# A change to a kernel

A Trainium2 kernel in raw Bass. Each change is traced through the code before it is run; then its result is given, and at the end why.

## The inputs

From the reference program:

~~~python
kernel_name = 'mk_vit_tower_d1_tok_img256_r4_248e32'
~~~

The reference program's inputs, by name, type and shape:

~~~text
x: float32 [32, 64, 64, 64]
L0_tok_ln_q_w: float32 [64]
L0_tok_ln_q_b: float32 [64]
L0_tok_Wq: float32 [64, 64]
L0_tok_ln_kv_w: float32 [64]
L0_tok_ln_kv_b: float32 [64]
L0_tok_Wkv: float32 [128, 64]
L0_tok_proj_w: float32 [64, 64]
L0_tok_proj_b: float32 [64]
L0_attn_Wx: float32 [64, 128]
L0_attn_bx: float32 [128]
L0_attn_Wbc: float32 [64, 256]
L0_attn_bbc: float32 [256]
L0_attn_Wd: float32 [64, 128]
L0_attn_bd: float32 [128]
L0_attn_Wy: float32 [128, 64]
L0_attn_by: float32 [64]
L0_ffn_w1s: float32 [255, 64]
L0_ffn_b1s: float32 [255]
L0_ffn_w2s: float32 [255, 64, 64]
L0_ffn_b2s: float32 [255, 64]
~~~

## The kernel

This version passes the check below. Parts that the changes do not touch are left out, as marked.

~~~python
import numpy as np
import concourse.bass as bass
from concourse import mybir
from contextlib import ExitStack
F32 = mybir.dt.float32
F32R = mybir.dt.float32r
ALU = mybir.AluOpType
ACT = mybir.ActivationFunctionType
AX = mybir.AxisListType
P = 128
B, C, HW = 32, 64, 64
S = 4
# ... lines 13 to 18 left out
TILES = B // 2
CH = 512
# ... lines 21 to 27 left out
def front(nc, ctx, banks, x):
    f = {}
    for slot, parts in ((1, (("w_p", (4, N_ST), F32), ("w_d", (2, N_ST), F32), ("w_y", (C,), F32), ("b_p", (5,), F32), ("top_d", (1,), F32), ("top", (1,), F32),
                             ("eps", (1,), F32), ("part_above", (2,), F32), ("xn2", (2, TOK), F32), ("mag", (2 * TOK,), F32), ("decay", (2, 2 * TOK), F32),
                             ("om", (2, 2 * TOK), F32))),
                        (2, (("w1", (256,), F32), ("b1", (256,), F32), ("b1_rest", (256,), F32), ("b1_part", (2, 256), BF16),
                             ("b1_sum", (256,), BF16), ("sq2", (TOK,), F32), ("r2", (TOK,), F32), ("drive", (2 * TOK,), F32), ("states", (2 * TOK,), F32),
                             ("y", (2 * TOK,), F32))),
                        (0, (("lg", (2, 8, 256), F32),))):
        at = 0
        for name, shape, dt in parts:
# ... lines 39 to 49 left out
    f["proj"] = banks.enter_context(nc.psum_tensor("s_proj", [P, 2, CH], F32))
# ... lines 51 to 57 left out
def half(b):
    return slice(C * b, C * b + C)
def tokenizer(nc, ctx, A, h1, avg, cen, x, f):
    def sb(name, shape, dt=F32):
        return ctx.enter_context(nc.sbuf_tensor(name, shape, dt))
    def bank(name):
        return ctx.enter_context(nc.psum_tensor(name, [P, CH], F32))
    def sem(name):
        return ctx.enter_context(nc.semaphore(name))
# ... lines 67 to 109 left out
    EPS_SET, AVERAGE, PARTS, FOLDED = 1, 2, 5, 6
# ... lines 111 to 123 left out
    block = ctx.enter_context(nc.Block(no_gpsimd_drain=True))
# ... lines 125 to 133 left out
    def _(pool):
        g = nc.gpsimd
        n = [0]
        def step(ins):
            ins.then_inc(masks, 1)
            n[0] += 1
            pool.wait_ge(masks, n[0])
        def band(view, fill_outside, lo_base, lo_pat, lo_mul, hi_base, hi_pat, hi_mul):
            step(g.affine_select(out=view, in_=view, compare_op=ALU.is_ge, fill=fill_outside, base=lo_base,
                                 pattern=lo_pat, channel_multiplier=lo_mul))
            step(g.affine_select(out=view, in_=view, compare_op=ALU.is_ge, fill=fill_outside, base=hi_base,
                                 pattern=hi_pat, channel_multiplier=hi_mul))
# ... lines 146 to 150 left out
        step(g.affine_select(out=cen[:, :], in_=cen[:, :], compare_op=ALU.not_equal, fill=1.0, base=0,
                             pattern=[[-1, P]], channel_multiplier=1))
# ... lines 153 to 209 left out
    b_p2, b_d, b_l2 = f["proj"], f["bank_delta"], f["bank_ln2"]
# ... lines 211 to 467 left out
    def _(v):
        d = nc.vector
        def slot(n):
# ... lines 471 to 525 left out
        def shift_scores(t):
# ... lines 527 to 529 left out
            for h in range(2):
                d.tensor_tensor(hs(b_s, h), hs(b_s, h), hb(mx, h), ALU.subtract).then_inc(done["scores_shifted"], 1)
# ... lines 532 to 537 left out
        def scale_exps(t):
# ... lines 539 to 541 left out
            d.tensor_tensor(b_s[:, :], b_s[:, :], rkv[:, :], ALU.mult).then_inc(done["exps_scaled"], 1)
# ... lines 543 to 547 left out
        def weigh(t):
# ... lines 549 to 554 left out
            for h in range(2):
                d.tensor_tensor(hs(a_sb, h), hs(b_s, h), hb(rc, h), ALU.mult).then_inc(done["weights"], 1)
        def q_var(t):
# ... lines 558 to 560 left out
            d.scalar_tensor_tensor(rq[:, :], rq[:, :], -1.0, b_x[:, TOK:2 * TOK], ALU.mult, ALU.add).then_inc(done["q_var"], 1)
        def q_scale(t):
# ... lines 563 to 568 left out
            d.tensor_tensor(qs[:, :], b_x[:, 0:TOK], rq[:, :], ALU.mult).then_inc(done["q_scaled"], 1)
# ... lines 570 to 576 left out
        def zero_front():
# ... lines 578 to 582 left out
            d.memset(f["top"][:, :], DELTA_TOP).then_inc(zeroed, 1)
            d.memset(f["w1"][:, NODES:256], 0.0).then_inc(zeroed, 1)
        def delta_limit():
            v.wait_ge(f["is_loaded"], FRONT_LOADS)
            d.tensor_scalar(f["top_d"][:, :], f["b_p"][:, 3:4], -1.0, DELTA_TOP, ALU.mult, ALU.add).then_inc(f["is_negated"], 1)
        def bias_parts():
            b1, rest, part, above, total, parts = (f[n] for n in "b1 b1_rest b1_part part_above b1_sum is_parts".split())
# ... lines 590 to 592 left out
            d.scalar_tensor_tensor(rest[:, :], part[:, 0, :], above[:, 0:1], b1[:, :], ALU.mult, ALU.add).then_inc(parts, 1)
            v.wait_ge(parts, 2)
            d.tensor_copy(part[:, 1, :], rest[:, :]).then_inc(parts, 1)
            v.wait_ge(parts, 3)
            d.scalar_tensor_tensor(rest[:, :], part[:, 1, :], above[:, 1:2], rest[:, :], ALU.mult, ALU.add).then_inc(parts, 1)
            v.wait_ge(parts, 4)
            d.tensor_copy(total[:, :], rest[:, :]).then_inc(parts, 1)
        def normalise_first(i):
            v.wait_ge(f["is_rstd2"], i + 1)
            d.tensor_tensor(f["xn2"][:, i, :], b_l2[:, 0:TOK], f["r2"][:, :], ALU.mult).then_inc(f["is_norm2"], 1)
        def scan_first():
# ... lines 604 to 606 left out
            d.scalar_tensor_tensor(two(om[:, 0, :]), b_p2[:, :, 0:TOK], b_p[:, 1:2], two(om[:, 0, :]), ALU.add, ALU.mult).then_inc(f["is_gated"], 1)
            v.wait_ge(f["is_gated"], 1)
            d.scalar_tensor_tensor(two(drive[:, :]), b_p2[:, :, TOK:2 * TOK], b_p[:, 0:1], two(om[:, 0, :]), ALU.add, ALU.mult).then_inc(f["is_driven"], 1)
            v.wait_ge(f["is_driven"], 1)
            v.wait_ge(f["is_decayed"], 1)
            for b in range(2):
                s = slice(TOK * b, TOK * b + TOK)
                d.tensor_tensor_scan(states[:, s], decay[:, 0, s], drive[:, s], 0.0, ALU.mult, ALU.add).then_inc(f["is_scanned"], 1)
            v.wait_ge(f["is_scanned"], 2)
            v.wait_ge(f["is_proj_c"], 1)
            d.scalar_tensor_tensor(two(y[:, :]), b_p2[:, :, 0:TOK], b_p[:, 2:3], two(states[:, :]), ALU.add, ALU.mult).then_inc(f["is_gated_y"], 1)
        for t in range(TILES + 4):
            first = t == TILES + 2
# ... lines 620 to 657 left out
    def _(pe):
        mm = nc.tensor.matmul
# ... lines 660 to 771 left out
        def centre_first(i):
# ... lines 773 to 777 left out
            mm(b_l2[:, 0:TOK], cen[:, :], h1[:, TOK * i:TOK * i + TOK], start=True, stop=True).then_inc(f["is_centred2"], 1)
        def variance_first(i):
            pe.wait_ge(f["is_squared2"], i + 1)
            mm(b_l2[:, TOK:2 * TOK], avg[:, :], f["sq2"][:, :], start=True, stop=True).then_inc(f["is_var2"], 1)
# ... lines 782 to 854 left out
I32 = mybir.dt.int32
U32 = mybir.dt.uint32
NODES = 255
LEVELS = 8
NT = TILES * 4
ROW = 144
UNITS = 12
GRP = 32
BLK = 128
TOKENS = B * TOK
# ... lines 865 to 878 stand in the diff
        return ctx.enter_context(nc.semaphore("r_" + name))
    w_p, w_d, w_y, b_p, top_d, top, w1, b1_sum, eps = (f[n] for n in "w_p w_d w_y b_p top_d top w1 b1_sum eps".split())
    sq2, r2, xn2, mag, drive, states, y, decay, om, lg = (f[n] for n in "sq2 r2 xn2 mag drive states y decay om lg".split())
    sq3, r3 = (sb(n, [P, TOK]) for n in ("sq3", "r3"))
    xn3, h2 = (sb(n, [P, 2, TOK]) for n in ("xn3", "h2"))
    pay = sb("pay", [P, 2, QC, ROW])
    bits = sb("bits", [P, 2, LEVELS - 1, QC])
    pw = sb("pw", [P, 2, QC, 2])
    right, left = (sb(n, [P, QC]) for n in ("right", "left"))
    grp = sb("grp", [P, QC])
# ... lines 889 to 891 left out
    base = sb("base", [P, 2, GRP])
    rank, slot, slot_i = sb("rank", [P, QC, GRP]), sb("slot", [P, QC]), sb("slot_i", [P, 2, QC], I32)
    fill = sb("fill", [P, ROW])
    ones, block_no, row_at = sb("ones", [GRP, LATE]), sb("block_no", [GRP, LATE]), sb("row_at", [1, EARLY])
    upto, next_less = sb("upto", [GRP, GRP]), sb("next_less", [GRP, GRP])
    count, count_i = sb("count", [1, GRP]), sb("count_i", [GRP, 1], I32)
    full, used, rest, blocks, block_end, free_blocks, lead, lead_step = (sb(n, [GRP, 1]) for n in
        ("full", "used", "rest", "blocks", "block_end", "free_blocks", "lead", "lead_step"))
    ended = sb("ended", [GRP, LATE])
    at_block, lead_row = sb("at_block", [1, LATE]), sb("lead_row", [1, LATE])
    def bank(name, n=1):
        return banks.enter_context(nc.psum_tensor("s_" + name, [P, n, CH], F32))
    b_p2, b_d, b_l2, b_g = f["proj"], f["bank_delta"], f["bank_ln2"], bank("logits", 2)
    b_l3, b_t = (bank(n)[:, 0, :] for n in ("ln3", "turn"))
    consts, filled, table, wt_ready = (sem(n) for n in "consts filled table wt_ready".split())
    parts, centred2, squared2, var2, ln2, rstd2, norm2, proj_bx, proj_c, proj_d = (f["is_" + n] for n in
        "parts centred2 squared2 var2 ln2 rstd2 norm2 proj_bx proj_c proj_d".split())
    below_top, exp_delta, softplus, decayed, one_minus, gated, driven, scanned, gated_y = (f["is_" + n] for n in
        "below_top exp_delta softplus decayed one_minus gated driven scanned gated_y".split())
    centred3, squared3, var3, ln3, rstd3, norm3 = (sem(n + "3") for n in "centred squared var ln rstd norm".split())
    y_out, h2_ready = sem("y_out"), sem("h2_ready")
    h_rows, h_kept, x_rows, x_kept, logits, logits_kept = (sem(n) for n in "h_rows h_kept x_rows x_kept logits logits_kept".split())
    chosen, magnitudes, grouped, hot_ready, ranked, ranks_used, rank_hot, slotted, slots_ready, weights, steps, tables_ready = (sem(n) for n in
        "chosen magnitudes grouped hot_ready ranked ranks_used rank_hot slotted slots_ready weights steps tables_ready".split())
    table_part, table_sum = sem("table_part"), sem("table_sum")
    COUNTED, FLOORED, LEADS, ENDED = (1, 5), (2, 6), 7, (4, 10)
# ... lines 918 to 924 stand in the diff
    table_loads, late = [0], {}
    @block.sync
    def _(sp):
        n = 0
        def ld(dst, src):
            nonlocal n
            sp.dma_start(dst, src).then_inc(table, 16)
            n += 16
        sp.wait_ge(consts, CONST_ALL)
        spare = rows_d[SPARE * BLK:SPARE * BLK + BLK, :]
        sp.dma_start(spare, fill[:, :]).then_inc(filled, 16)
        sp.wait_ge(filled, 16)
        heads = rows_d[0:SPARE * BLK, :].rearrange("(g r) c -> g (r c)", g=GRP)
        pads = spare[0:BLK - 1, :].rearrange("(o r) c -> o (r c)", o=1)
        sp.dma_start(heads[:, 0:(BLK - 1) * ROW], pads.broadcast_to([GRP, (BLK - 1) * ROW])).then_inc(filled, 16)
        w2 = A["w2T"]
        for l in range(6):
            k, side = l // 2, l % 2
            n0, cn = 2 ** l - 1, 2 ** l
            if l == 5:
                ld(wt[half(side), :, k + 1, :], w2[:, n0:n0 + cn, :])
                continue
            r = GRP // cn
            for v in range(cn):
                ld(wt[half(side), v * r:(v + 1) * r, k + 1, :], w2[:, n0 + v:n0 + v + 1, :].broadcast_to([C, r, C]))
        for side in range(2):
            ld(wt[half(side), :, 4, :], w2[:, 63:127, :].rearrange("d (g u) o -> d g u o", u=2)[:, :, side, :])
# ... lines 952 to 969 stand in the diff
    def _(pool):
        g = nc.gpsimd
        n = [0]
        def step(ins):
            ins.then_inc(consts, 1)
            n[0] += 1
            pool.wait_ge(consts, n[0])
        step(g.memset(ident[:, :], 0.0))
        step(g.affine_select(out=ident[:, :], in_=ident[:, :], compare_op=ALU.not_equal, fill=1.0, base=0, pattern=[[-1, P]], channel_multiplier=1))
        step(g.memset(hot[:, QC, :], 0.0))
        step(g.iota(group_no[:, :], pattern=[[1, GRP]], base=0, channel_multiplier=0, allow_small_or_imprecise_dtypes=True))
        step(g.iota(region[:, :], pattern=[[REG * BLK, GRP]], base=BLK - 1, channel_multiplier=0, allow_small_or_imprecise_dtypes=True))
        step(g.iota(base[:, 0, :], pattern=[[REG * BLK, GRP]], base=BLK - 1, channel_multiplier=0, allow_small_or_imprecise_dtypes=True))
        step(g.memset(tri[:, :], 1.0))
        step(g.affine_select(out=tri[:, :], in_=tri[:, :], compare_op=ALU.is_ge, fill=0.0, base=-1, pattern=[[1, P]], channel_multiplier=-1))
# ... lines 985 to 992 stand in the diff
        step(g.memset(upto[:, :], 1.0))
        step(g.affine_select(out=upto[:, :], in_=upto[:, :], compare_op=ALU.is_ge, fill=0.0, base=0, pattern=[[1, GRP]], channel_multiplier=-1))
# ... lines 995 to 1000 stand in the diff
        def done(ins):
            ins.then_inc(weights, 1)
            m[0] += 1
            return ins
        def path_weights(c):
            if not live(c):
                return
            q = c % 2
            pool.wait_ge(magnitudes, 2 * c + 2)
            if c > 1:
                pool.wait_ge(scattered[c % 2], 16 * QC * (c // 2))
            u = lambda k: pay[:, q, :, P0 + 6 + k]
            done(g.iota(pay[:, q, :, ID0:ID0 + 1].bitcast(I32), pattern=[[P, QC], [0, 1]], base=P * QC * c, channel_multiplier=1))
            done(g.tensor_tensor(u(1), pw[:, q, :, 0], bits[:, q, 5, :], ALU.mult))
            done(g.tensor_tensor(right[:, :], pw[:, q, :, 1], bits[:, q, 5, :], ALU.mult))
            pool.wait_ge(weights, m[0])
            done(g.tensor_tensor(u(0), pw[:, q, :, 0], u(1), ALU.subtract))
            done(g.tensor_tensor(left[:, :], pw[:, q, :, 1], right[:, :], ALU.subtract))
            done(g.tensor_tensor(u(5), right[:, :], bits[:, q, 6, :], ALU.mult))
            pool.wait_ge(weights, m[0])
            done(g.tensor_tensor(u(4), right[:, :], u(5), ALU.subtract))
            done(g.tensor_tensor(u(3), left[:, :], bits[:, q, 6, :], ALU.mult))
# ... lines 1023 to 1025 left out
        def scatter(c, k):
            if not live(c):
                return
            if k == 0:
                pool.wait_ge(slots_ready, c + 1)
                pool.wait_ge(h_kept, 2 * c + 2)
                pool.wait_ge(x_kept, 2 * c + 2)
            if c < EARLY_CHUNKS - 1:
                if k == 1:
                    pool.wait_ge(decayed, 2 * (c + 2) + 2)
                if k == 2:
                    pool.wait_ge(x_kept, 2 * (c + 1) + 1)
# ... lines 1038 to 1045 left out
            g.indirect_dma_start(rows_d, bass.IndirectOffsetOnAxis(ap=slot_i[:, c % 2, k:k + 1], axis=0), pay[:, c % 2, k, :], None).then_inc(scattered[c % 2], 16)
# ... lines 1047 to 1054 left out
    def _(act):
        a = nc.scalar
        def square2(c, k):
# ... lines 1058 to 1063 left out
            a.activation(sq2[:, :], b_l2[:, 0:TOK], ACT.Square).then_inc(squared2, 1)
        def log_var2(c, k):
# ... lines 1066 to 1071 left out
            a.activation(r2[:, :], b_l2[:, TOK:2 * TOK], ACT.Ln, bias=eps[:, :]).then_inc(ln2, 1)
# ... lines 1073 to 1077 left out
        def delta_kept(c, k):
# ... lines 1079 to 1084 left out
            a.activation(mag[:, :], b_d[:, :], ACT.Relu, scale=-1.0, bias=top_d[:, :]).then_inc(below_top, 1)
        def delta_exp(c, k):
# ... lines 1087 to 1089 left out
            a.activation(mag[:, :], mag[:, :], ACT.Exp, scale=-1.0, bias=top[:, :]).then_inc(exp_delta, 1)
# ... lines 1091 to 1111 left out
        def residual(c, k):
# ... lines 1113 to 1119 left out
            a.activation(h2[:, i % 2, :], b_p2[:, 0, TOK:2 * TOK], ACT.Identity, bias=b_p[:, 4:5]).then_inc(h2_ready, 1)
        def square3(c, k):
# ... lines 1122 to 1127 left out
            a.activation(sq3[:, :], b_l3[:, 0:TOK], ACT.Square).then_inc(squared3, 1)
        def log_var3(c, k):
# ... lines 1130 to 1135 left out
            a.activation(r3[:, :], b_l3[:, TOK:2 * TOK], ACT.Ln, bias=eps[:, :]).then_inc(ln3, 1)
# ... lines 1137 to 1143 left out
        def keep_h(c, k):
# ... lines 1145 to 1147 left out
            if c > 1:
                act.wait_ge(scattered[c % 2], 16 * QC * (c // 2))
            a.activation(turned_rows(c, k, H0), b_t[:, 0:TOK].rearrange("p (f b c) -> p f b c", f=2, b=2), ACT.Copy).then_inc(h_kept, 1)
        def keep_x(c, k):
# ... lines 1152 to 1154 left out
            if c > 1:
                act.wait_ge(scattered[c % 2], 16 * QC * (c // 2))
            a.activation(turned_rows(c, k, X0), b_t[:, 0:TOK].rearrange("p (f b c) -> p f b c", f=2, b=2), ACT.Copy).then_inc(x_kept, 1)
        def keep_logits(c, k, b):
# ... lines 1159 to 1164 left out
            a.activation(lg[:, c % 2, n:n + 2, :], b_g[:, b, :].rearrange("p (f n) -> p f n", f=2), ACT.Copy).then_inc(logits_kept, 1)
        def path_mags(c):
# ... lines 1167 to 1170 left out
            if c > 1:
                act.wait_ge(scattered[c % 2], 16 * QC * (c // 2))
# ... lines 1173 to 1212 left out
    def _(v):
        d = nc.vector
        two = lambda a: a.rearrange("p (b t) -> p b t", b=2)
        def normalise2(c, k):
# ... lines 1217 to 1223 left out
            d.tensor_tensor(xn2[:, i % 2, :], b_l2[:, 0:TOK], r2[:, :], ALU.mult).then_inc(norm2, 1)
        def gate(c, k):
# ... lines 1226 to 1230 left out
            d.scalar_tensor_tensor(two(om[:, i % 2, :]), b_p2[:, :, 0:TOK], b_p[:, 1:2], two(om[:, i % 2, :]), ALU.add, ALU.mult).then_inc(gated, 1)
        def drive_in(c, k):
# ... lines 1233 to 1236 left out
            d.scalar_tensor_tensor(two(drive[:, :]), b_p2[:, :, TOK:2 * TOK], b_p[:, 0:1], two(om[:, i % 2, :]), ALU.add, ALU.mult).then_inc(driven, 1)
        def scan(c, k):
# ... lines 1239 to 1243 left out
            for b in range(2):
                s = slice(TOK * b, TOK * b + TOK)
                d.tensor_tensor_scan(states[:, s], decay[:, i % 2, s], drive[:, s], 0.0, ALU.mult, ALU.add).then_inc(scanned, 1)
        def gate_y(c, k):
# ... lines 1248 to 1254 left out
            d.scalar_tensor_tensor(two(y[:, :]), b_p2[:, :, 0:TOK], b_p[:, 2:3], two(states[:, :]), ALU.add, ALU.mult).then_inc(gated_y, 1)
        def normalise3(c, k):
# ... lines 1257 to 1263 left out
            d.tensor_tensor(xn3[:, i % 2, :], b_l3[:, 0:TOK], r3[:, :], ALU.mult).then_inc(norm3, 1)
        def level(c, l):
            q, s = c % 2, 2 ** (LEVELS - 1 - l) - 1
            if l < 5:
                d.tensor_scalar(bits[:, q, l, :], lg[:, q, :, l], 0.0, float(2 ** (4 - l)), ALU.is_gt, ALU.mult).then_inc(chosen, 1)
# ... lines 1269 to 1286 left out
        def one_hot(c):
# ... lines 1288 to 1292 left out
            if c == 0:
                v.wait_ge(consts, CONST_ROUTE)
            else:
                v.wait_ge(ranked, c)
            d.tensor_tensor(hot[:, 0:QC, :], grp[:, :].rearrange("p (n o) -> p n o", o=1).broadcast_to([P, QC, GRP]),
                            group_no[:, :].rearrange("p (o g) -> p o g", o=1).broadcast_to([P, QC, GRP]), ALU.is_equal).then_inc(hot_ready, 1)
        def slots(c):
# ... lines 1300 to 1303 left out
            d.tensor_tensor(rank[:, :, :], b_t[:, 0:QC * GRP].rearrange("p (n g) -> p n g", g=GRP),
                            base[:, q, :].rearrange("p (o g) -> p o g", o=1).broadcast_to([P, QC, GRP]), ALU.add).then_inc(ranks_used, 1)
            d.tensor_tensor(base[:, 1 - q, :], b_t[:, QC * GRP:(QC + 1) * GRP], base[:, q, :], ALU.add).then_inc(ranks_used, 1)
            v.wait_ge(ranks_used, 2 * c + 2)
            d.tensor_tensor(rank[:, :, :], rank[:, :, :], hot[:, 0:QC, :], ALU.mult).then_inc(rank_hot, 1)
            v.wait_ge(rank_hot, c + 1)
            if c > 1:
                v.wait_ge(scattered[c % 2], 16 * QC * (c // 2))
            d.tensor_reduce(slot[:, :], rank[:, :, :], AX.X, ALU.add).then_inc(slotted, 1)
            v.wait_ge(slotted, c + 1)
            d.tensor_copy(slot_i[:, q, :], slot[:, :]).then_inc(slots_ready, 1)
        n = [0]
        def step(ins):
            ins.then_inc(steps, 1)
            n[0] += 1
            v.wait_ge(steps, n[0])
        def count_rows():
            d.tensor_tensor(count[:, :], base[0:1, 0, :], region[0:1, :], ALU.subtract).then_inc(table_part, 1)
# ... lines 1322 to 1326 left out
        def ends_early():
            v.wait_ge(table_part, FLOORED[0])
            d.tensor_scalar(free_blocks[:, :], full[:, :], -1.0, float(REG), ALU.mult, ALU.add).then_inc(table_part, 1)
            v.wait_ge(table_sum, SUMMED[0])
            step(d.tensor_copy(block_end[:, :], b_d[0:GRP, ENDS]))
            d.tensor_scalar(ended[:, 0:EARLY], block_no[:, 0:EARLY], block_end[:, :], None, ALU.is_ge).then_inc(table_part, 1)
# ... lines 1333 to 1335 left out
        def table_early():
            v.wait_ge(table_sum, ROWS_READY[0])
            d.tensor_copy(gid[0:1, 0:EARLY], b_d[0:1, 288:288 + EARLY]).then_inc(tables_ready, 1)
            d.scalar_tensor_tensor(row0[0:1, 0:EARLY], b_d[0:1, 320:320 + EARLY], float(BLK), row_at[:, :], ALU.mult, ALU.add).then_inc(tables_ready, 1)
# ... lines 1340 to 1348 left out
        def ends_late():
            v.wait_ge(table_sum, ROWS_READY[0])
            d.tensor_scalar(free_blocks[:, :], blocks[:, :], -1.0, float(REG), ALU.mult, ALU.add).then_inc(table_part, 1)
# ... lines 1352 to 1354 left out
            d.tensor_copy(lead_step[:, :], b_t[0:GRP, LEAD]).then_inc(table_part, 1)
        def table_late():
            v.wait_ge(table_sum, ROWS_READY[1])
            d.tensor_scalar(gid[0:1, EARLY:NBLK], b_t[0:1, 0:LATE], float(GRP - 1), None, ALU.min).then_inc(tables_ready, 1)
# ... lines 1359 to 1361 left out
            d.scalar_tensor_tensor(row0[0:1, EARLY:NBLK], at_block[:, :], float(BLK), lead_row[:, :], ALU.mult, ALU.add).then_inc(tables_ready, 1)
# ... lines 1363 to 1394 left out
    def _(pe):
        mm = nc.tensor.matmul
        def centre2(c, k):
# ... lines 1398 to 1402 left out
            mm(b_l2[:, 0:TOK], cen[:, :], h1[:, TOK * i:TOK * i + TOK], start=True, stop=True).then_inc(centred2, 1)
        def spread2(c, k):
# ... lines 1405 to 1407 left out
            mm(b_l2[:, TOK:2 * TOK], avg[:, :], sq2[:, :], start=True, stop=True).then_inc(var2, 1)
# ... lines 1409 to 1437 left out
        def project_y(c, k):
# ... lines 1439 to 1441 left out
            if 2 * c + k == 0:
                pe.wait_ge(consts, CONST_LN)
# ... lines 1444 to 1446 left out
            mm(b_p2[:, 0, TOK:2 * TOK], ident[:, :], h1[:, TOK * i:TOK * i + TOK], start=False, stop=True).then_inc(y_out, 1)
        def turn_h(c, k):
# ... lines 1449 to 1452 left out
            if i == 0:
                pe.wait_ge(consts, CONST_LN)
            if k == 1:
                pe.wait_ge(x_kept, i)
# ... lines 1457 to 1470 left out
        def centre3(c, k):
# ... lines 1472 to 1477 left out
            mm(b_l3[:, 0:TOK], cen[:, :], h2[:, i % 2, :], start=True, stop=True).then_inc(centred3, 1)
        def spread3(c, k):
# ... lines 1480 to 1482 left out
            mm(b_l3[:, TOK:2 * TOK], avg[:, :], sq3[:, :], start=True, stop=True).then_inc(var3, 1)
        def score(c, k):
# ... lines 1485 to 1490 left out
            else:
                pe.wait_ge(parts, 5)
                pe.wait_ge(consts, CONST_ROUTE)
# ... lines 1494 to 1499 left out
        def ranks(c):
            if not live(c):
                return
            pe.wait_ge(hot_ready, c + 1)
            pe.wait_ge(x_kept, 2 * c + 2)
            flat = hot[:, :, :].rearrange("p n g -> p (n g)")
            n = (QC + 1) * GRP
            mm(b_t[:, 0:n], tri[:, :], flat, start=True, stop=False)
            for s in range(1, QC + 1):
                j = mm(b_t[:, GRP * s:n], one[:, :], flat[:, 0:n - GRP * s], start=False, stop=s == QC)
            j.then_inc(ranked, 1)
        def turn_count(last, bank):
            pe.wait_ge(table_part, COUNTED[last])
            if not last:
                pe.wait_ge(consts, CONST_TABLE)
                pe.wait_ge(below_top, 2 * CHN)
            else:
                pe.wait_ge(slots_ready, CHN)
            mm(bank[0:GRP, COUNT], count[:, :], ones[0:1, 0:1], start=True, stop=True).then_inc(table_sum, 1)
        def sum_early():
            pe.wait_ge(table_part, FLOORED[0])
            mm(b_d[0:GRP, ENDS], upto[:, :], full[:, :], start=True, stop=True).then_inc(table_sum, 1)
        def rows_early():
            pe.wait_ge(table_part, ENDED[0])
            mm(b_d[0:1, 288:288 + EARLY], ones[:, 0:1], ended[:, 0:EARLY], start=True, stop=True)
            mm(b_d[0:1, 320:320 + EARLY], free_blocks[:, :], ended[:, 0:EARLY], start=True, stop=True).then_inc(table_sum, 1)
        def sum_late():
            pe.wait_ge(table_part, LEADS)
            mm(b_t[0:GRP, ENDS], upto[:, :], blocks[:, :], start=True, stop=True)
            mm(b_t[0:GRP, LEAD], next_less[:, :], lead[:, :], start=True, stop=True).then_inc(table_sum, 1)
        def rows_late():
# ... lines 1531 to 1534 left out
            mm(b_t[0:1, 2 * LATE:3 * LATE], lead[0:1, 0:1], ones[0:1, :], start=False, stop=True).then_inc(table_sum, 1)
# ... lines 1536 to 1539 left out
        for t in range(2, CHN + 3):
# ... lines 1541 to 1543 left out
            if early:
                turn_count(0, b_d)
            turn_h(t - 3, 1)
            project_c(t - 2, 1)
            spread2(t - 1, 1)
            turn_x(t - 3, 1)
            project_y(t - 2, 1)
            score(t - 2, 0)
            if early:
                sum_early()
            centre3(t - 2, 1)
            project_bx(t - 1, 0)
            centre2(t, 0)
            spread3(t - 2, 1)
# ... lines 1558 to 1564 stand in the diff
            project_y(t - 1, 0)
            turn_h(t - 2, 0)
            project_d(t, 0)
# ... lines 1568 to 1609 stand in the diff
        with eng.Fori(PEELED, TURNS - ahead) as k:
            for j in range(TURN):
                step(k, j)
        for m in range(PAIRS - TURN * ahead, PAIRS + skew):
            step(m // TURN, m % TURN)
    @block.sync
    def _(sp):
# ... lines 1617 to 1623 stand in the diff
        sp.wait_ge(tables_ready, 2)
        for q in range(2):
            sp.wait_ge(scattered[q], 16 * QC * EARLY_CHUNKS // 2)
        for i in range(ROWS):
            load(0, i)
        sp.wait_ge(tables_ready, 4)
        for q in range(2):
            sp.wait_ge(scattered[q], 8 * NT)
        with sp.Fori(1, TURNS) as k:
            for i in range(ROWS):
                load(k, i)
# ... lines 1635 to 1658 stand in the diff
                q = k if j >= 3 else k - 1
                if due(q):
                    v.wait_ge(written[i], 16 * q)
                    v.wait_ge(written[i + 1], 16 * q)
                d.tensor_tensor(orow[:, i:i + 2, :], rb[:, 0:P].rearrange("p (b c) -> p b c", b=2), rows[:, i:i + 2, H0:H0 + C], ALU.add).then_inc(back_kept, 1)
            if there(m - 2):
# ... lines 1665 to 1689 stand in the diff
                n = (j + 1) % TURN
                q = k if j + 1 < TURN else k + 1
# ... lines 1692 to 1778 stand in the diff
            i = b % ROWS
            pool.wait_ge(rows_in[i], 16 * (b // ROWS + 1))
# ... lines 1781 to 1787 stand in the diff
                                         bounds_check=TOKENS - 1, oob_is_err=False).then_inc(written[i], 16)
        for i in range(ROWS):
            pool.wait_ge(written[i], 16 * TURNS)
def program(nc, A, out):
    rows_d = nc.dram_tensor("rows_by_group", ((SPARE + 1) * BLK, ROW), F32, kind="Internal").ap()
    with ExitStack() as top:
        h1, avg, cen = (top.enter_context(nc.sbuf_tensor(n, [P, w], F32)) for n, w in (("h1", TILES * TOK), ("avg", P), ("cen", P)))
        x = top.enter_context(nc.sbuf_tensor("x_px", [P, NX, PIX], F32))
        banks = ExitStack()
# ... lines 1797 to 1808 stand in the diff
        return [node]
    return [node] + preorder(2 * node + 1, level + 1) + preorder(2 * node + 2, level + 1)
_INS = ["x", "L0_attn_Wy", "L0_attn_by", "L0_ffn_b2s"]
def kernel(**inputs):
    import concourse.bacc as bacc
    from concourse.bass_utils import run_bass_kernel_spmd
    arrays = {n: np.ascontiguousarray(inputs[n]) for n in _INS}
    order = preorder()
    tok_weights = np.concatenate([np.asarray(inputs["L0_tok_" + n]) for n in ("Wq", "Wkv", "proj_w")]).T
    tok_vectors = np.stack([np.asarray(inputs["L0_tok_" + n]) for n in ("ln_q_w", "ln_q_b", "ln_kv_w", "ln_kv_b", "proj_b")], axis=1)
    arrays["tok_in"] = np.tile(np.concatenate([tok_weights, tok_vectors], axis=1), (2, 1))
# ... lines 1820 to 1825 left out
    A = {n: nc.dram_tensor("in_" + n, a.shape, mybir.dt.from_np(a.dtype), kind="ExternalInput").ap() for n, a in arrays.items()}
    out = nc.dram_tensor("out", (TOKENS, C), F32, kind="ExternalOutput").ap()
    program(nc, A, out)
    r = run_bass_kernel_spmd(nc, [{"in_" + n: a for n, a in arrays.items()}], core_ids=[0])
    return r.results[0]["out"].reshape(B, TOK, C)
~~~

## The check

Each version is built for the chip and then run in the instruction-level simulator with its race detector on. The run must end, and the outputs must be finite and agree with the reference within bounds. A version can fail by a data race, a semaphore race, a deadlock, NaN or inf, wrong values, a read of memory that it has not written, or a refusal by the build. The simulator fills memory that was never written with NaN and refuses most reads of bytes that still belong to an earlier tile. The race detector takes semaphore waits and drains, with what follows from them, as order. Queue order serves between TensorE's matmuls and transposes, except in the row-tile case below; on another engine it does not order a compute instruction's write after an earlier compute instruction's read, whatever the distance. It also counts as data races, when nothing orders them, two engines on one PSUM bank and 32-partition quadrant, reads included; two matmuls from different row tiles of one tiling mode into one bank and quadrant; and two Pool instructions in which different Q7 cores both read or both write the same 16 partitions, the cores being counted from each operand's start partition. A wait on an engine's compute instruction covers its earlier compute instructions. Most reads of SBUF or PSUM bytes last written under another tensor's name are refused, padding included.

## Change 1, to the kernel above

~~~diff
--- before.py
+++ after.py
@@ -865,14 +865,15 @@
 NBLK = (TOKENS + GRP * (BLK - 1)) // BLK
 NBLK += -NBLK % 8
 X0, P0, H0, ID0 = 0, 64, 76, 140
-KT, BIAS_EVEN, BIAS_ODD, PATH0 = 6, 0, 7, 96
+KT, PATH0 = 6, 96
+PARTS, PART_STEP, PATH_COLS = 3, 48, 144
 REG = TOKENS // BLK + 1
 SPARE = GRP * REG
 CHN, QC = TILES // 2, 8
 EARLY_CHUNKS = CHN - 2
 EARLY = 16
 LATE = NBLK - EARLY
-def scan_and_route(nc, ctx, banks, A, h1, avg, cen, f, wt, gid, row0, ident, rows_d):
+def scan_and_route(nc, ctx, banks, A, h1, avg, cen, f, wt, gid, row0, ident, mixing, rows_d):
     def sb(name, shape, dt=F32):
         return ctx.enter_context(nc.sbuf_tensor("r_" + name, shape, dt))
     def sem(name):
@@ -918,7 +919,7 @@
     COLUMN, SUMMED, ROWS_READY = (1, 4), (2, 5), (3, 6)
     scattered = [sem(f"scattered{q}") for q in range(2)]
     block = ctx.enter_context(nc.Block(no_gpsimd_drain=True))
-    CONST_LN, CONST_ROUTE, CONST_ALL, CONST_TABLE = 2, 9, 13, 21
+    CONST_LN, CONST_ROUTE, CONST_ALL, CONST_TABLE, CONST_MIX = 2, 9, 12, 20, 26
     COUNT, ENDS, LEAD = (slice(448 + i, 449 + i) for i in range(3))
     def live(c):
         return 0 <= c < CHN
@@ -952,18 +953,17 @@
             for m in range(2):
                 ld(wt[half(side), :, 5 + m, :], w2[:, 127:255, :].rearrange("d (g u) o -> d g u o", u=4)[:, :, 2 * m + side, :])
         b2 = A["L0_ffn_b2s"]
-        for first, slot in ((PATH0, BIAS_EVEN), (PATH0 + UNITS, BIAS_ODD)):
-            for l in range(6):
-                n0, cn = 2 ** l - 1, 2 ** l
-                r = GRP // cn
-                q = first + l
-                ld(wt[q:q + 1, :, slot, :].rearrange("q (v r) o -> q v r o", r=r),
-                   b2[n0:n0 + cn, :].rearrange("(q v r) o -> q v r o", q=1, r=1).broadcast_to([1, cn, r, C]))
-            for l, per in ((6, 2), (7, 4)):
-                n0, cn = 2 ** l - 1, 2 ** l
-                for u in range(per):
-                    q = first + (6 if l == 6 else 8) + u
-                    ld(wt[q:q + 1, :, slot, :], b2[n0:n0 + cn, :].rearrange("(q g u) o -> q g u o", q=1, u=per)[:, :, u, :])
+        for l in range(6):
+            n0, cn = 2 ** l - 1, 2 ** l
+            r = GRP // cn
+            ld(wt[l:l + 2 * PART_STEP + 1:PART_STEP, :, 0, :].rearrange("q (v r) o -> q v r o", r=r),
+               b2[n0:n0 + cn, :].rearrange("(q v r) o -> q v r o", q=1, r=1).broadcast_to([PARTS, cn, r, C]))
+        for l, per in ((6, 2), (7, 4)):
+            n0, cn = 2 ** l - 1, 2 ** l
+            for u in range(per):
+                q = (6 if l == 6 else 8) + u
+                ld(wt[q:q + 2 * PART_STEP + 1:PART_STEP, :, 0, :],
+                   b2[n0:n0 + cn, :].rearrange("(q g u) o -> q g u o", q=1, u=per)[:, :, u, :].broadcast_to([PARTS, GRP, C]))
         sp.wait_ge(filled, 32)
         table_loads[0] = n
     @block.gpsimd
@@ -985,8 +985,7 @@
         step(g.memset(one[:, :], 1.0))
         step(g.memset(fill[:, :], 0.0))
         step(g.iota(fill[:, ID0:ID0 + 1].bitcast(I32), pattern=[[0, 1]], base=TOKENS, channel_multiplier=0))
-        step(g.memset(wt[:, :, BIAS_EVEN, :], 0.0))
-        step(g.memset(wt[:, :, BIAS_ODD, :], 0.0))
+        step(g.memset(wt[:, :, 0, :], 0.0))
         step(g.memset(ones[:, :], 1.0))
         step(g.iota(block_no[:, :], pattern=[[1, LATE]], base=0, channel_multiplier=0, allow_small_or_imprecise_dtypes=True))
         step(g.iota(row_at[:, :], pattern=[[BLK, EARLY]], base=BLK - 1, channel_multiplier=0, allow_small_or_imprecise_dtypes=True))
@@ -995,6 +994,13 @@
         step(g.memset(next_less[:, :], 0.0))
         step(g.affine_select(out=next_less[:, :], in_=next_less[:, :], compare_op=ALU.not_equal, fill=-1.0, base=0, pattern=[[-1, GRP]], channel_multiplier=1))
         step(g.affine_select(out=next_less[:, :], in_=next_less[:, :], compare_op=ALU.not_equal, fill=1.0, base=-1, pattern=[[-1, GRP]], channel_multiplier=1))
+        select, ident_b, path_w = mixing
+        step(g.memset(select[:, :, :], 0.0))
+        for k in range(PARTS):
+            step(g.affine_select(out=select[:, :, :], in_=select[:, :, :], compare_op=ALU.not_equal, fill=1.0, base=PART_STEP * k,
+                                 pattern=[[1, UNITS], [0, C]], channel_multiplier=-1))
+        step(g.tensor_copy(ident_b[:, :], ident[:, :]))
+        step(g.memset(path_w[:, :, :], 0.0))
         for q in range(2):
             g.memset(pay[:, q, :, ID0 + 1:ROW], 0.0)
         m = [0]
@@ -1558,7 +1564,8 @@
             project_d(t - 1, 1)
             spread2(t, 0)
             project_c(t - 1, 0)
-            ranks(t - 3)
+            if t - 3 < CHN - 1:
+                ranks(t - 3)
             if early:
                 rows_early()
             score(t - 2, 1)
@@ -1568,42 +1575,43 @@
             project_bx(t - 1, 1)
             centre3(t - 1, 0)
             turn_x(t - 2, 0)
+        late["ranks"] = lambda: ranks(CHN - 1)
         late["turn_count"], late["sum"], late["rows"] = lambda: turn_count(1, b_t), sum_late, rows_late
     scan_done = {"b_p2": (h2_ready, 2 * CHN), "b_d": (tables_ready, 2), "b_l2": (norm2, 2 * CHN), "b_g": (logits_kept, 4 * CHN), "b_l3": (norm3, 2 * CHN)}
-    return block, (tables_ready, scattered, table, table_loads[0], late, scan_done, (b_p2, b_d, b_l2, b_g, b_l3, b_t))
-def mix_blocks(nc, ctx, block, routed, wt, gid, row0, ident, rows_d, out_d):
+    return block, (tables_ready, scattered, table, table_loads[0], late, scan_done, (consts, CONST_MIX), (b_p2, b_d, b_l2, b_g, b_l3))
+def mix_blocks(nc, ctx, block, routed, wt, gid, row0, ident, mixing, rows_d, out_d):
     def sb(name, shape, dt=F32):
         return ctx.enter_context(nc.sbuf_tensor(name, shape, dt))
     def sem(name):
         return ctx.enter_context(nc.semaphore(name))
-    ROWS, RING = 16, 4
+    ROWS, RING, SPLITS = 16, 4, 4
     PAIRS, TURN = NBLK // 2, ROWS // 2
     TURNS, PEELED = NBLK // ROWS, 2
+    HALF = UNITS // 4
+    select, ident_b, path_w = mixing
     rows = sb("m_rows", [P, ROWS, ROW])
-    xs = sb("m_xs", [P, RING, UNITS, C])
-    xsT = sb("m_xsT", [P, RING, KT, P])
+    x_twice = sb("m_x_twice", [P, 2, 2 * P])
+    partsT = sb("m_partsT", [P, SPLITS, 2 * P])
+    xsT = sb("m_xsT", [P, 2, KT, 2 * P])
     w_cur = sb("m_w_cur", [P, RING, KT + 1, C])
-    path_w = sb("m_path_w", [P, TURN, P])
-    biasT = sb("m_biasT", [P, 2, P])
     oT = sb("oT", [P, 2, P])
     orow = sb("orow", [P, ROWS, C])
-    tables_ready, scattered, table, table_loads, late, scan_done, (b_p2, b_d, b_l2, b_g, b_l3, b_t) = routed
-    turned = [[b_p2[:, 0, :], b_p2[:, 1, :]], [b_d, b_l2]]
-    ob = [b_g[:, i, :] for i in range(2)]
-    rb, pb = b_l3, b_t
+    tables_ready, scattered, table, table_loads, late, scan_done, (consts, CONST_MIX), (b_p2, b_d, b_l2, b_g, b_l3) = routed
+    spread_to = [b.rearrange("p a n -> p (a n)") for b in (b_p2[:, :, :], b_g[:, :, :])]
+    ob, xb, rb = b_d, b_l2, b_l3
     PATHS = slice(PATH0, PATH0 + 2 * UNITS)
-    def path_bank(m):
-        return rb if isinstance(m, int) and m < 2 else pb
-    scaled, turned_a, turned_b, turned_p, kept_a, kept_b, kept_p, w_kept, mixed, mixed_kept, back, back_kept, weighed = (sem("m_" + n) for n in
-        "scaled turned_a turned_b turned_p kept_a kept_b kept_p w_kept mixed mixed_kept back back_kept weighed".split())
+    def rest(j, k):
+        return path_w[:, j, PART_STEP * k:PART_STEP * k + 2 * UNITS]
+    def top_half(a):
+        return a.bitcast(BF16).rearrange("p (n t) -> p n t", t=2)[:, :, 1]
+    scaled, x_turned, turned, x_kept, parts_kept, split, spreads, w_kept, mixed, mixed_kept, back, back_kept, weighed = (sem("m_" + n) for n in
+        "scaled x_turned turned x_kept parts_kept split spreads w_kept mixed mixed_kept back back_kept weighed".split())
     rows_in = [sem(f"m_rows_in{i}") for i in range(ROWS)]
     written = [sem(f"m_written{i}") for i in range(ROWS)]
     def due(n):
         return not isinstance(n, int) or n > 0
     def there(m):
         return not isinstance(m, int) or 0 <= m < PAIRS
-    def by_scalar(m):
-        return isinstance(m, int) and m < TURN
     def steps_of(eng, step, skew, ahead=0):
         for m in range(-ahead, PEELED * TURN):
             step(m // TURN, m % TURN)
@@ -1617,7 +1625,6 @@
         def load(k, i):
             b = ROWS * k + i
             if due(b - ROWS + 1):
-                sp.wait_ge(scaled, b - ROWS + 1)
                 sp.wait_ge(written[i], 16 * k)
             r = sp.value_load(row0[0:1, b:b + 1] if isinstance(b, int) else row0[0:1, bass.ds(b, 1)], min_val=0, max_val=SPARE * BLK)
             sp.dma_start(rows[:, i, :], rows_d[bass.ds(r, BLK), :]).then_inc(rows_in[i], 16)
@@ -1635,24 +1642,27 @@
     @block.vector
     def _(v):
         d = nc.vector
-        d.memset(biasT[:, :, :], 0.0).then_inc(kept_p, 1)
         def step(k, j):
             m = TURN * k + j
-            for h in range(2):
-                if there(m):
-                    b, i = 2 * m + h, 2 * j + h
-                    v.wait_ge(weighed, m + 1)
-                    if due(b - RING + 1):
-                        v.wait_ge(turned_a, b - RING + 1)
-                        v.wait_ge(turned_b, b - RING + 1)
-                    d.tensor_tensor(xs[:, i % RING, :, :], rows[:, i, X0:X0 + C].rearrange("p (o c) -> p o c", o=1).broadcast_to([P, UNITS, C]),
-                                    path_w[:, j, PATH0 + UNITS * h:PATH0 + UNITS * h + UNITS].rearrange("p (u o) -> p u o", o=1).broadcast_to([P, UNITS, C]), ALU.mult).then_inc(scaled, 1)
-                if there(m - 1) and not (h and by_scalar(m - 1)):
-                    b, i = 2 * m - 2 + h, (2 * j - 2 + h) % ROWS
-                    v.wait_ge(turned_b, b + 1)
-                    if due(m - 2):
-                        v.wait_ge(mixed, m - 2)
-                    d.tensor_copy(xsT[:, i % RING, 4:KT, :], turned[h][1][:, 0:2 * P].rearrange("p (u n) -> p u n", u=2)).then_inc(kept_b, 2 if by_scalar(m - 1) else 1)
+            if there(m + 1):
+                n = (j + 1) % TURN
+                v.wait_ge(weighed, m + 2)
+                d.tensor_tensor(rest(n, 1), rest(n, 2), top_half(rest(n, 2)), ALU.subtract).then_inc(split, 1)
+                v.wait_ge(split, 2 * m + 3)
+                d.tensor_tensor(rest(n, 0), rest(n, 1), top_half(rest(n, 1)), ALU.subtract).then_inc(split, 1)
+            if isinstance(m, int) and m == 0:
+                late["slots"]()
+                late["count_rows"]()
+            if there(m - 1):
+                p, i = m - 1, (j - 1) % 2
+                v.wait_ge(x_kept, 2 * p + 2)
+                if due(p - 1):
+                    v.wait_ge(mixed, p - 1)
+                for h in range(2):
+                    v.wait_ge(spreads, 2 * p + h + 1)
+                    x2 = x_twice[:, i, :].rearrange("p (o n) -> p o n", o=1).broadcast_to([P, HALF, 2 * P])
+                    d.tensor_tensor(xsT[:, i, HALF * h:HALF * h + HALF, :], spread_to[h][:, 0:HALF * 2 * P].rearrange("p (u n) -> p u n", u=HALF), x2,
+                                    ALU.mult).then_inc(scaled, 1)
             if there(m - 3):
                 i = (2 * j - 6) % ROWS
                 v.wait_ge(back, m - 2)
@@ -1665,25 +1675,23 @@
                 v.wait_ge(mixed, m - 1)
                 if due(m - 3):
                     v.wait_ge(back, m - 3)
-                d.tensor_copy(oT[:, j % 2, :], ob[j % 2][:, 0:P]).then_inc(mixed_kept, 1)
+                d.tensor_copy(oT[:, j % 2, :], ob[:, 0:P]).then_inc(mixed_kept, 1)
             if not isinstance(m, int):
                 return
-            if m == 0:
-                late["slots"]()
-                late["count_rows"]()
             if m == 1:
                 late["floor"]()
             if m == 2:
                 late["ends"]()
             if m == 3:
                 late["table"]()
-        steps_of(v, step, 3)
+        steps_of(v, step, 3, 1)
     @block.scalar
     def _(act):
         a = nc.scalar
         act.preload_act_table_set("gelu_and_others")
         act.wait_ge(table, table_loads)
         act.wait_ge(tables_ready, 2)
+        act.wait_ge(consts, CONST_MIX)
         def step(k, j):
             m = TURN * k + j
             if there(m + 1):
@@ -1692,87 +1700,88 @@
                 for i in (2 * n, 2 * n + 1):
                     act.wait_ge(rows_in[i], 16 * (q + 1))
                 if due(m + 1 - TURN):
-                    act.wait_ge(turned_p, m + 2 - TURN)
+                    act.wait_ge(turned, m + 2 - TURN)
                 a.activation(path_w[:, n, PATHS].rearrange("p (b u) -> p b u", b=2), rows[:, 2 * n:2 * n + 2, P0:P0 + UNITS], ACT.Gelu).then_inc(weighed, 1)
             if isinstance(m, int) and m == -1:
                 late["path_mags"]()
-            if isinstance(m, int) and 2 * m == EARLY:
-                act.wait_ge(tables_ready, 4)
-            for h in range(2):
-                if there(m):
-                    b, i = 2 * m + h, 2 * j + h
+            if there(m):
+                act.wait_ge(x_turned, m + 1)
+                if due(m - 1):
+                    act.wait_ge(scaled, 2 * m - 2)
+                for g in range(2):
+                    a.activation(x_twice[half(g), j % 2, :], xb[0:C, 0:2 * P], ACT.Copy).then_inc(x_kept, 1)
+                act.wait_ge(turned, m + 1)
+                if due(m - SPLITS + 1):
+                    act.wait_ge(mixed, m - SPLITS + 1)
+                a.activation(partsT[:, j % SPLITS, :], xb[:, 2 * P:4 * P], ACT.Copy).then_inc(parts_kept, 1)
+            if there(m - 1):
+                for h in range(2):
+                    b, i = 2 * m - 2 + h, 2 * j - 2 + h
+                    if isinstance(b, int) and b == EARLY:
+                        act.wait_ge(tables_ready, 4)
                     g = act.value_load(gid[0:1, b:b + 1] if isinstance(b, int) else gid[0:1, bass.ds(b, 1)], min_val=0, max_val=GRP - 1)
-                    if due(m - 1):
-                        act.wait_ge(mixed, m - 1)
-                    a.activation(w_cur[:, i % RING, :, :], wt[:, bass.ds(g, 1), h:h + KT + 1, :].rearrange("p o k c -> p (o k) c"), ACT.Copy).then_inc(w_kept, 1)
-                    act.wait_ge(turned_a, b + 1)
-                    kept = a.activation(xsT[:, i % RING, 0:4, :], turned[h][0][:, :].rearrange("p (u n) -> p u n", u=4), ACT.Copy)
-                    if h and by_scalar(m):
-                        act.wait_ge(turned_b, b + 1)
-                        kept = a.activation(xsT[:, i % RING, 4:KT, :], turned[h][1][:, 0:2 * P].rearrange("p (u n) -> p u n", u=2), ACT.Copy)
-                    kept.then_inc(kept_a, 1)
-            if there(m):
-                act.wait_ge(turned_p, m + 1)
-                if due(m - 1):
-                    act.wait_ge(mixed, m - 1)
-                if isinstance(m, int) and m < 2:
-                    act.wait_ge(kept_p, 1)
-                a.activation(biasT[PATHS, j % 2, :], path_bank(m)[PATHS, 0:P], ACT.Copy).then_inc(kept_p, 1)
-        steps_of(act, step, 2, 1)
+                    if due(m - 2):
+                        act.wait_ge(mixed, m - 2)
+                    a.activation(w_cur[:, i % RING, :, :], wt[:, bass.ds(g, 1), 0:KT + 1, :].rearrange("p o k c -> p (o k) c"), ACT.Copy).then_inc(w_kept, 1)
+        steps_of(act, step, 1, 1)
     @block.tensor
     def _(pe):
         mm = nc.tensor.matmul
         def step(k, j):
             m = TURN * k + j
-            if isinstance(m, int):
-                if m == 1:
-                    late["turn_count"]()
-                if m == 2:
-                    late["sum"]()
-                if m == 3:
-                    late["rows"]()
-            for h in range(2):
-                if there(m):
-                    b, i = 2 * m + h, 2 * j + h
-                    pe.wait_ge(scaled, b + 1)
-                    if due(b - 1):
-                        pe.wait_ge(kept_a, b - 1)
-                    for u in range(4):
-                        t = nc.tensor.transpose(turned[h][0][:, P * u:P * u + P], xs[:, i % RING, 2 * u:2 * u + 2, :].rearrange("p a c -> p (a c)"), ident[:, :])
-                    t.then_inc(turned_a, 1)
-                    if due(b - 1):
-                        pe.wait_ge(kept_b, b - 1)
-                    for u in range(2):
-                        t = nc.tensor.transpose(turned[h][1][:, P * u:P * u + P], xs[:, i % RING, 8 + 2 * u:10 + 2 * u, :].rearrange("p a c -> p (a c)"), ident[:, :])
-                    t.then_inc(turned_b, 1)
+            if there(m - 1):
+                p, i = m - 1, (j - 1) % SPLITS
+                pe.wait_ge(parts_kept, p + 1)
+                for h in range(2):
+                    if due(p):
+                        pe.wait_ge(scaled, 2 * p - 1 + h)
+                    for u in range(HALF):
+                        pair = 2 * (HALF * h + u)
+                        t = mm(spread_to[h][:, 2 * P * u:2 * P * u + 2 * P], select[:, pair:pair + 2, :].rearrange("p n c -> p (n c)"), top_half(partsT[:, i, :]),
+                               start=True, stop=True)
+                    t.then_inc(spreads, 1)
             if there(m):
                 pe.wait_ge(weighed, m + 1)
-                pe.wait_ge(kept_p, m + 1)
-                if isinstance(m, int) and m < EARLY // 2:
-                    mm(path_bank(m)[PATHS, 0:P], path_w[:, j, PATHS], ident[:, :], start=True, stop=True).then_inc(turned_p, 1)
-                else:
-                    nc.tensor.transpose(pb[:, 0:P], path_w[:, j, :], ident[:, :]).then_inc(turned_p, 1)
-            if there(m - 1):
-                i = (2 * j - 2) % RING
-                pe.wait_ge(kept_a, 2 * m)
-                pe.wait_ge(kept_b, 2 * m)
-                pe.wait_ge(kept_p, m + 1)
-                pe.wait_ge(w_kept, 2 * m)
-                if due(m - 2):
-                    pe.wait_ge(mixed_kept, m - 2)
+                if due(m):
+                    pe.wait_ge(x_kept, 2 * m)
+                for h in range(2):
+                    t = nc.tensor.transpose(xb[0:C, P * h:P * h + P], rows[:, 2 * j + h, X0:X0 + C], ident[:, :])
+                t.then_inc(x_turned, 1)
+                if isinstance(m, int) and m == 0:
+                    late["ranks"]()
+                pe.wait_ge(split, 2 * m + 2)
+                if due(m):
+                    pe.wait_ge(parts_kept, m)
+                for h in range(2):
+                    t = mm(xb[:, 2 * P + P * h:3 * P + P * h], top_half(path_w[:, j, UNITS * h:UNITS * h + P]), ident_b[:, :], start=True, stop=True)
+                t.then_inc(turned, 1)
+            if there(m - 3):
+                pe.wait_ge(mixed_kept, m - 2)
+                if due(m - 3):
+                    pe.wait_ge(back_kept, m - 3)
+                nc.tensor.transpose(rb[:, 0:P], oT[:, (j - 1) % 2, :], ident[:, :]).then_inc(back, 1)
+            if there(m - 2):
+                p, i = m - 2, (2 * j - 4) % RING
+                pe.wait_ge(scaled, 2 * p + 2)
+                pe.wait_ge(w_kept, 2 * p + 2)
+                if due(p):
+                    pe.wait_ge(mixed_kept, p)
                 for u in range(KT + 1):
                     for h in range(2):
-                        data = biasT[:, (j + 1) % 2, :] if u == KT * h else xsT[:, i + h, u - 1 + h, :]
-                        t = mm(ob[(j + 1) % 2][C * h:C * h + C, 0:P], w_cur[:, i + h, u, :], data, start=u == 0, stop=u == KT)
+                        data = xsT[:, (j - 2) % 2, u - 1, P * h:P * h + P] if u else partsT[:, (j - 2) % SPLITS, P * h:P * h + P]
+                        t = mm(ob[C * h:C * h + C, 0:P], w_cur[:, i + h, u, :], data, start=u == 0, stop=u == KT)
                 t.then_inc(mixed, 1)
-            if there(m - 2):
-                pe.wait_ge(mixed_kept, m - 1)
-                if due(m - 2):
-                    pe.wait_ge(back_kept, m - 2)
-                nc.tensor.transpose(rb[:, 0:P], oT[:, j % 2, :], ident[:, :]).then_inc(back, 1)
+            if not isinstance(m, int):
+                return
+            if m == 1:
+                late["turn_count"]()
+            if m == 2:
+                late["sum"]()
+            if m == 3:
+                late["rows"]()
         for signal, n in scan_done.values():
             pe.wait_ge(signal, n)
-        steps_of(pe, step, 2)
+        steps_of(pe, step, 3)
     @block.gpsimd
     def _(pool):
         for b in range(NBLK):
@@ -1781,7 +1790,7 @@
             pool.wait_ge(back_kept, b // 2 + 1)
             if b // 2 + 4 < PAIRS:
                 if b % 2 == 0:
-                    pool.wait_ge(turned_b, b + 8)
+                    pool.wait_ge(turned, b // 2 + 5)
                 else:
                     pool.wait_ge(mixed, b // 2 + 3)
             nc.gpsimd.indirect_dma_start(out_d, bass.IndirectOffsetOnAxis(ap=rows[:, i, ID0:ID0 + 1].bitcast(I32), axis=0), orow[:, i, :], None,
@@ -1797,12 +1806,14 @@
         f = front(nc, top, banks, x)
         with ExitStack() as ctx:
             tokenizer(nc, ctx, A, h1, avg, cen, x, f)
-        wt = top.enter_context(nc.sbuf_tensor("wt", [P, GRP, KT + 2, C], F32))
+        wt = top.enter_context(nc.sbuf_tensor("wt", [P, GRP, KT + 1, C], F32))
         gid, row0 = (top.enter_context(nc.sbuf_tensor(n, [1, P], I32)) for n in ("gid", "row0"))
         ident = top.enter_context(nc.sbuf_tensor("ident", [P, P], F32))
+        mixing = [top.enter_context(nc.sbuf_tensor("m_" + n, shape, dt)) for n, shape, dt in
+                  (("select", [P, UNITS, C], BF16), ("ident_b", [P, P], BF16), ("path_w", [P, 8, PATH_COLS], F32))]
         with ExitStack() as ctx:
-            block, routed = scan_and_route(nc, ctx, banks, A, h1, avg, cen, f, wt, gid, row0, ident, rows_d)
-            mix_blocks(nc, ctx, block, routed, wt, gid, row0, ident, rows_d, out)
+            block, routed = scan_and_route(nc, ctx, banks, A, h1, avg, cen, f, wt, gid, row0, ident, mixing, rows_d)
+            mix_blocks(nc, ctx, block, routed, wt, gid, row0, ident, mixing, rows_d, out)
             banks.close()
 def preorder(node=0, level=0):
     if level == LEVELS - 1:
~~~

### Trace

1. Hunks in order.
 - Constants: BIAS_EVEN and BIAS_ODD go; PARTS=3, PART_STEP=48, PATH_COLS=144 arrive.
 - `CONST_*` values are renumbered and CONST_MIX=26 is added.
 - Bias loads go to wt slot 0 on three partitions each.
 - Pool: one wt memset, then `select`, `ident_b` and `path_w` are built.
 - `ranks(CHN-1)` moves to the mix phase.
 - Mix: `xs` and `biasT` go; `x_twice`, `partsT` and a pair-wide `xsT` arrive. Banks are renamed: `spread_to` = b_p2 and b_g, `ob, xb, rb = b_d, b_l2, b_l3`.
 - New semaphores: x_turned, turned, x_kept, parts_kept, split, spreads.
 - Loads lose the `scaled` wait. The vector, scalar and tensor steps are rewritten. Pool throttles on `turned`.
 - wt shrinks to KT+1 slots; the mixing buffers are allocated outside.

2. Do the const counts agree? ident 2, hot 3, group_no 4, region 5, base 6, tri 8, one 9 (CONST_ROUTE). Fill takes 10 and 11, wt 12 (CONST_ALL). ones, block_no and row_at reach 15, upto 17, next_less 20 (CONST_TABLE). select takes 21 to 24, ident_b 25, path_w 26 (CONST_MIX). They agree. ACT waits CONST_MIX before its first write to path_w; PE and vector follow it through `weighed`.

3. Is the arithmetic right? `select` is one where 48k+n-p=0, so p = n, 48+n, 96+n. Gelu goes to path_w columns 96..119, the first remainder to 48..71, the second to 0..23. Cutting 24 mantissa bits in three 8-bit pieces is exact. For h=1 the stationary columns are 12..139, below 144. Transposed rows 0..11, 48..59 and 96..107 then hold that block's pieces, and `select` sums them into the weight of unit `pair` on rows 0..63 and `pair+1` on rows 64..127. This matches wt slots 1..6. Rows outside meet zeros in slot 0 and hold finite numbers.

4. Are the bias loads legal? `wt[l:l+97:48, :, 0, :]` takes three partitions through dim 0. For l=1..4 the source is [3, cn, r, 64] with repeats in dims 0 and 2, so both sides may have four real dims where the earlier form had three. The Trainium skill does not state a limit on dims for a plain DMA; this remains an unresolved build risk.

5. Does each spread matmul stay in a bank? u=0,1,2 cover columns 0–255, 256–511 and 512–767 of a two-bank tensor, so none crosses 512. Each is start and stop, and nothing accumulates. The reading `tensor_tensor` has one PSUM input (spread) and one SBUF input (`x_twice`), which is legal.

6. Spread reuse for p: `pe.wait_ge(scaled, 2*p - 1 + h)`. For p=1 this is 1 then 2, the two products of pair 0. xsT reuse waits `mixed` p-1, so slot p%2 is free. partsT with four slots waits `mixed, m-3`, which covers pair m-4. x_twice waits `scaled` 2m-2, the products of pair m-2. All hold.

7. Rows: load k=1 waits `written[i]` alone. That scatter waited `back_kept`, which waited `back` on PE. PE's earlier x transpose of that row and ACT's gelu read (through `weighed`) come before it, so the removed `scaled` wait is covered.

8. Start-up order: vector step -1 makes split 1 and 2. PE m=0 waits weighed 1, turns x, runs `late["ranks"]`, then waits split 2. Vector m=0 waits weighed 2, then calls slots, which need the ranks just issued. ACT m=-1 supplies weighed 1 and path_mags before blocking on x_turned at m=0. No cycle appears. The bodies of slots and path_mags are partly left out.

9. The bank `xb` = b_l2 has two users in one step. Columns 0–255 on partitions 0..63 take the x transposes; columns 256–511 on partitions 0..127 take the parts. 512 fp32 columns are 2 KiB, so both regions are the same bank, and quadrants 0 and 1 are shared. Is ACT kept off the bank while PE writes?

10. First side, the x transposes of m. PE has waited `parts_kept, p + 1` with p=m-1, i.e. m, and `x_kept, 2*m`. Both of ACT's reads of step m-1 are complete. This side is closed.

11. Second side, the parts matmuls of m. PE issues `t.then_inc(x_turned, 1)`, then `pe.wait_ge(split, 2*m + 2)` and, if due, `pe.wait_ge(parts_kept, m)`, then `mm(xb[:, 2 * P + P * h:3 * P + P * h], ...)`. ACT meanwhile passes `act.wait_ge(x_turned, m + 1)` and runs `a.activation(x_twice[half(g), j % 2, :], xb[0:C, 0:2 * P], ACT.Copy)` twice. Does some wait of PE cover these copies? They raise x_kept to 2m+2, but PE waits only 2m before the transposes; 2m+2 is waited by PE at the next step.

12. Check through the other waits. At m=0, split 2 comes from vector step -1, which waited only weighed 1, issued by ACT before its copies. `late["ranks"]` waits hot_ready and the scan's own x_kept, a different semaphore. At m=5, split 12 comes from vector step 4, which waited weighed 6, set by ACT at its step 4; that step's copies are for pair 4. parts_kept 5 is also pair 4. In the last pair the same holds. So ACT's read of pair m and PE's matmul of pair m are unordered for every m.

13. The Trainium skill's PSUM page says a TensorE write and a ScalarE read in one bank and 32-partition quadrant collide even at disjoint columns. The columns being disjoint does not help.

14. Remaining banks: `ob` writes wait `mixed_kept, p`; `rb` writes wait `back_kept`; each bank has one reader there. The final copy from xb of parts waits `turned`, and the next write waits parts_kept. These close.

15. Weighing: the unordered pair on b_l2 is present in every step, on any schedule, and is met first in the mix phase at m=0. The four-dim bias DMA is only a possibility ahead of it. A data race on the PSUM bank is the forecast.

Verdict before the run: it fails with a data race (chance of passing: 7 in 100).

### Result

The version was refused by the build.

~~~text
ValueError: Unable to balance aps with more than 3 dims for APs wt and in_L0_ffn_b2s with shapes [3, 32, 1, 64] and [3, 1, 32, 64]; aps [[688128, 3], [448, 32], [1, 1], [1, 64]] and [[0, 3], [64, 1], [0, 32], [1, 64]]
  line 1815, in program: block, routed = scan_and_route(nc, ctx, banks, A, h1, avg, cen, f, wt, gid, row0, ident, mixing, rows_d)
  line 927, in scan_and_route: @block.sync
  line 959, in _: ld(wt[l:l + 2 * PART_STEP + 1:PART_STEP, :, 0, :].rearrange("q (v r) o -> q v r o", r=r),
  line 932, in ld: sp.dma_start(dst, src).then_inc(table, 16)
~~~

## Trying a fix

Step 4 found the build fault: line 959 reaches `ld` with shapes [3, 32, 1, 64] and [3, 1, 32, 64], over the limit of 3 dims. Each of the three partitions needs its own load. Step 11 found the hidden race on `xb`: the parts matmuls need `x_kept` 2m+2 first.

~~~diff
--- before.py
+++ after.py
@@ -957,6 +957,7 @@
             n0, cn = 2 ** l - 1, 2 ** l
             r = GRP // cn
-            ld(wt[l:l + 2 * PART_STEP + 1:PART_STEP, :, 0, :].rearrange("q (v r) o -> q v r o", r=r),
-               b2[n0:n0 + cn, :].rearrange("(q v r) o -> q v r o", q=1, r=1).broadcast_to([PARTS, cn, r, C]))
+            for q in range(l, l + 2 * PART_STEP + 1, PART_STEP):
+                ld(wt[q:q + 1, :, 0, :].rearrange("q (v r) o -> q v r o", r=r),
+                   b2[n0:n0 + cn, :].rearrange("(q v r) o -> q v r o", q=1, r=1).broadcast_to([1, cn, r, C]))
         for l, per in ((6, 2), (7, 4)):
             n0, cn = 2 ** l - 1, 2 ** l
@@ -1751,4 +1752,5 @@
                     late["ranks"]()
                 pe.wait_ge(split, 2 * m + 2)
+                pe.wait_ge(x_kept, 2 * m + 2)
                 if due(m):
                     pe.wait_ge(parts_kept, m)
~~~

The split loads take the one-partition form that the kernel before the change built. The later loads have matched shapes [3, 32, 64], so they should balance. The new wait puts both `x_twice` copies before the parts matmuls; those copies need only `x_turned` of this pair and `scaled` of pair m-2, so no cycle appears. `table` ends at 992, as before. Left-out bodies and SBUF space remain risks, and so does a further race in the rewritten pipeline. Chance of passing: 68 in 100.

The patched version passed the check.

The run confirms both hunks together; it was not on a chip. The load hunk cures the refusal and keeps three partitions; that every level needs the split is untested. The wait closes step 11's pair and gives up ACT's copies overlapping PE's parts matmuls; a separate bank for the parts might avoid that, but no run tried it. "need only `x_turned`" is false: `act.wait_ge(rows_in[i], 16 * (q + 1))` stands earlier in ACT's step.

## Why change 1 failed

The deciding rule is the builder's, taken from its message: it balances the two patterns of a DMA in at most three dims. Before the change, `wt[q:q + 1, ...]` with `broadcast_to([1, cn, r, C])` kept the partition dimension at size 1.

For the race, the rule is the PSUM page's in the Trainium skill: a bank and quadrant allow one engine at a time. Earlier, the turned x and the paths had separate banks.

On a chip. The build refuses this version, so no program exists and nothing reaches a chip.

The trace in hindsight. Step 4 reached the line and the shape, then left it as "an unresolved build risk", and step 15 ranked it below the bank race. A refusal comes before any race, so it deserved first place if believed. The printed code showed the hint: the old load kept q=1 and looped over `first`, and the new one added a partition count of 3. Step 4 also limited the risk to l=1..4; the build stopped at l=0. Its "both sides" was off too: the destination's v and r form one run of 32 groups, so only the source can have four dims above size 1.

Steps 11 to 13 hold by the code and the PSUM page's bank rule. No run tested that race alone: the failing version was never built, and the patched version already had the wait on `x_kept`.

To carry over. When a DMA that repeats its source is widened from one partition to several, count the dimensions of both access patterns against the old form, zero steps included. Do not drop an inner size-1 entry that stands between two zero-step entries: [3, 1, 32, 64] was refused, while the old [1, cn, r, 64], with its size-1 partition entry outermost, was accepted. A new outer count above 1 on an already three-dimensional repeat can be refused by the builder.
